# A change to a kernel

A Trainium2 kernel in raw Bass. Each change is traced through the code before it is run; then its result is given, and at the end why.

## The inputs

From the reference program:

~~~python
kernel_name = 'mk_conv_seq_d2_conv_nchw512_r4_e050a8'
~~~

The reference program's inputs, by name, type and shape:

~~~text
x: float32 [2, 128, 32, 32]
L0_conv_bn1_g: float32 [128]
L0_conv_bn1_b: float32 [128]
L0_conv_bn2_g: float32 [128]
L0_conv_bn2_b: float32 [128]
L0_conv_qw: float32 [8, 16, 16]
L0_conv_kw: float32 [8, 16, 16]
L0_conv_vw: float32 [8, 16, 16]
L0_conv_out_w: float32 [128, 128]
L0_conv_out_b: float32 [128]
L0_conv_off_dw_w: float32 [16, 1, 6, 6]
L0_conv_off_dw_b: float32 [16]
L0_conv_off_pw_w: float32 [2, 16]
L0_conv_cpb_w1: float32 [2, 32]
L0_conv_cpb_b1: float32 [32]
L0_conv_cpb_w2: float32 [32, 32]
L0_conv_cpb_b2: float32 [32]
L0_conv_cpb_w3: float32 [32, 1]
L0_conv_cpb_b3: float32 [1]
L0_conv_mlp_w1: float32 [512, 128]
L0_conv_mlp_b1: float32 [512]
L0_conv_mlp_w2: float32 [128, 512]
L0_conv_mlp_b2: float32 [128]
L1_conv_bn1_g: float32 [128]
L1_conv_bn1_b: float32 [128]
L1_conv_bn2_g: float32 [128]
L1_conv_bn2_b: float32 [128]
L1_conv_qw: float32 [8, 16, 16]
L1_conv_kw: float32 [8, 16, 16]
L1_conv_vw: float32 [8, 16, 16]
L1_conv_out_w: float32 [128, 128]
L1_conv_out_b: float32 [128]
L1_conv_off_dw_w: float32 [16, 1, 6, 6]
L1_conv_off_dw_b: float32 [16]
L1_conv_off_pw_w: float32 [2, 16]
L1_conv_cpb_w1: float32 [2, 32]
L1_conv_cpb_b1: float32 [32]
L1_conv_cpb_w2: float32 [32, 32]
L1_conv_cpb_b2: float32 [32]
L1_conv_cpb_w3: float32 [32, 1]
L1_conv_cpb_b3: float32 [1]
L1_conv_mlp_w1: float32 [512, 128]
L1_conv_mlp_b1: float32 [512]
L1_conv_mlp_w2: float32 [128, 512]
L1_conv_mlp_b2: float32 [128]
~~~

## The kernel

This version passes the check below. Parts that the changes do not touch are left out, as marked.

~~~python
from contextlib import ExitStack
import numpy as np
import concourse.bass as bass
from concourse import mybir
F32 = mybir.dt.float32
F32R = mybir.dt.float32r
BF16 = mybir.dt.bfloat16
ALU = mybir.AluOpType
ACT = mybir.ActivationFunctionType
AX_X = mybir.AxisListType.X
LAYERS, B, C, H, W = 2, 2, 128, 32, 32
G, DH = 8, 16
HW = H * W
KS, DF = 6, 4
HD = WD = 8
NKV = HD * WD
# ... lines 17 to 20 left out
PAD = H + 2
SEGS = LAYERS * B
PAIRS = G // 2
UNITS = SEGS * PAIRS
ROWS = CT = 4
STRIDES = 8
PHASES = 2 * UNITS
UNIT_STEPS = 2 * STRIDES
SEG_STEPS = PAIRS * UNIT_STEPS
ALL_STEPS = SEGS * SEG_STEPS
# ... lines 31 to 36 stand in the diff
FY_ROWS = len(PRODUCTS) * CT
BIAS_ROWS = (FY_ROWS, FY_ROWS + 1, FY_ROWS + 2)
VEC = ["bn1_g", "bn1_b", "bn2_g", "bn2_b", "out_b", "mlp_b2", "dw_b", "w1x", "w1y", "b1", "b3"]
COLS, _at = {}, 0
for _name, _n in ([(v, 1) for v in VEC] + [("mlp_b1", 4), ("dw_w", KS * KS), ("pw", 2 * 2 * PAIRS), ("qw", 128)]
                  + [("kw", 128), ("vw", 128), ("out_w", 128), ("w2", 128), ("b2_row", 128), ("w3", STRIDES * 32),
# ... lines 43 to 54 left out
BEFORE_SLOTS = {
# ... lines 56 to 59 left out
    ("act", "offset_tanh", 0): 34, ("dve", "positions", 0): 37, ("pe", "spread", 0): 36,
    ("act", "features", 0): 36, ("act", "spread_out", 0): 37, ("dve", "features_sign", 0): 39,
    ("act", "distances", 0): 38, ("act", "distances", 1): 39, ("act", "distances", 2): 40,
    ("act", "distances", 3): 41, ("dve", "hats", 0): 42, ("dve", "hats", 1): 44,
    ("pool", "hat_products", 0): 42, ("pool", "hat_products", 1): 44, ("dve", "hat_products", 0): 45,
    ("dve", "hat_products", 1): 46, ("pe", "sample", 0): 47, ("dve", "sample_out", 0): 49,
# ... lines 66 to 87 stand in the diff
    for (engine, stage, part) in list(BEFORE_SLOTS) + list(AFTER_SLOTS):
        parts[engine, stage] = max(parts.get((engine, stage), 0), part + 1)
    def put(engine, step, stage, n):
        at[engine].setdefault(step, []).append((stage, n))
# ... lines 92 to 105 stand in the diff
    for unit in range(1, UNITS):
        put("dve", UNIT_STEPS * (unit - 1) + TERMS_SLOT, "hidden_terms", unit)
    for seg in range(1, SEGS):
        for (engine, stage, part), step in BEFORE_SLOTS.items():
            put(engine, SEG_STEPS * (seg - 1) + step, stage, parts[engine, stage] * seg + part)
# ... lines 111 to 119 stand in the diff
        if step < ALL_STEPS:
            order += [("z", 2 * step), ("z", 2 * step + 1)]
        order += [(s, n) for s, n in PLAN["pe"].get(step, []) if s in RING_STAGES]
    place, filled, emptied = {}, [0] * RING, [0] * RING
    for k, (stage, n) in enumerate(order):
        pair = k % RING
        before = emptied[pair]
# ... lines 127 to 130 left out
PLACE = ring()
def build(nc, x_in, consts, weights, x_out, features_dram, fy_dram, reciprocals_dram):
    with ExitStack() as ctx:
        def sb(name, shape, dt=F32):
            return ctx.enter_context(nc.sbuf_tensor(name, shape, dt))
        def ps(name, n):
            return ctx.enter_context(nc.psum_tensor(name, [128, n], F32))
        def sem(name):
            return ctx.enter_context(nc.semaphore(name))
# ... lines 140 to 142 left out
        scale = sb("scale", [128, LAYERS, 2])
        work = sb("work", [128, HW])
        xn = xn2 = attended = work
        qpad = [sb(f"qpad{p}", [128, PAD, PAD]) for p in range(2)]
# ... lines 147 to 155 left out
        fy_part = [sb(f"fy_part{s}", [128, PAIRS, W], BF16) for s in range(3)]
        fy_rest = sb("fy_rest", [128, PAIRS, W])
        hat_x = sb("hat_x", [128, 512])
        big = sb("big", [128, MLP_PARTS * HW])
        mlp_h = big[:].rearrange("p (c n) -> p c n", n=HW)
        hat_y = big[:].rearrange("p (k n) -> p k n", k=CHUNKS)
# ... lines 162 to 168 stand in the diff
        values = [sb(f"values{p}", [128, C]) for p in range(2)]
        hx = [sb(f"hx{p}", [128, CT, STRIDES, W]) for p in range(2)]
        hy = [sb(f"hy{p}", [128, CT, STRIDES, H]) for p in range(2)]
        fy = [sb(f"fy{p}", [128, STRIDES, H], BF16) for p in range(2)]
        h1 = [sb(f"h1_{k}", [128, CT, HALF]) for k in range(H1_BUFS)]
        h2 = [sb(f"h2_{k}", [128, ROWS, HALF]) for k in range(H2_BUFS)]
# ... lines 175 to 182 left out
        scores = [ps(f"scores{k}", HALF) for k in range(2)]
        const_loaded = sem("const_loaded")
        x_loaded = [sem(f"x_loaded{b}") for b in range(B)]
        early_loaded = [sem(f"early_loaded{l}") for l in range(LAYERS)]
        late_loaded = [sem(f"late_loaded{l}") for l in range(LAYERS)]
# ... lines 188 to 199 left out
        fy_stored = sem("fy_stored")
# ... lines 201 to 203 left out
        distances_ready = sem("distances_ready")
        feat_loaded = [sem(f"feat_loaded{p}") for p in range(2)]
        fy_loaded = [sem(f"fy_loaded{p}") for p in range(2)]
        terms_ready = sem("terms_ready")
        w1y_ready = sem("w1y_ready")
        u_ready = sem("u_ready")
        pair_filled = [sem(f"pair_filled{k}") for k in range(RING)]
# ... lines 211 to 216 stand in the diff
        sums_packed = sem("sums_packed")
        reciprocal_ready = sem("reciprocal_ready")
        reciprocals_stored = sem("reciprocals_stored")
        reciprocals_spread = sem("reciprocals_spread")
        attended_ready = sem("attended_ready")
        x1_ready = sem("x1_ready")
        xn2_ready = sem("xn2_ready")
        out_stored = sem("out_stored")
        dve_order = sem("dve_order")
        act_order = sem("act_order")
        def w(l, name):
            a, b = COLS[name]
            return wts[l][:, a:b]
        def cst(name):
            a, b = CONST[name]
            return const[:, a:b]
        def bank(h):
            return slice(HALF * h, HALF * (h + 1))
        def pair_of(stage, n):
            return pairs[PLACE[stage, n][0]]
        def wait_filled(engine, stage, n):
            pair, filled, _, _ = PLACE[stage, n]
            engine.wait_ge(pair_filled[pair], filled)
        def wait_emptied(engine, stage, n):
            pair, _, _, emptied = PLACE[stage, n]
            engine.wait_ge(pair_emptied[pair], emptied)
        def conv_product(engine, seg, oy):
            q = qpad[seg % 2][:]
            taps = w(seg // B, "dw_w").rearrange("p (a k) -> p a k", a=1).broadcast_to([128, WD, KS * KS])\
                .rearrange("p o (a b) -> p o a b", a=KS)
            window = bass.AP(tensor=q.tensor, offset=q.offset + DF * oy * PAD,
                             ap=[q.ap[0], [DF, WD], [PAD, KS], [1, KS]])
            out = conv_prod[:, WD * oy:WD * (oy + 1)].rearrange("p o (a b) -> p o a b", a=KS)
            return engine.tensor_tensor(out, window, taps, ALU.mult)
# ... lines 251 to 280 stand in the diff
                if unit >= 2:
                    sp.wait_ge(h1_ready, UNIT_STEPS * (unit - 1))
                for xy, dst in ((0, hx[p]), (1, hy[p])):
                    f = features_dram[seg, xy, pair]
                    for r in range(ROWS):
                        src = bass.AP(tensor=f.tensor, offset=f.offset + CT * STRIDES * r * W,
                                      ap=[[0, HID], [1, CT * STRIDES * W]])
                        sp.dma_start(dst[HID * r:HID * (r + 1)].rearrange("p c t q -> p (c t q)"), src)\
# ... lines 289 to 302 stand in the diff
            sp.dma_start(wts[0][:, EARLY:], weights[0][:, EARLY:]).then_inc(late_loaded[0], 16)
            sp.dma_start(x[1][:], x_in[1]).then_inc(x_loaded[1], 16)
            sp.dma_start(wts[1][:, 0:EARLY], weights[1][:, 0:EARLY]).then_inc(early_loaded[1], 16)
            sp.dma_start(wts[1][:, EARLY:], weights[1][:, EARLY:]).then_inc(late_loaded[1], 16)
            for unit in range(UNITS):
                seg, pair = unit // PAIRS, unit % PAIRS
                if pair == 0:
                    store_features(seg)
                    load_features(unit)
                    store_fy(seg)
# ... lines 313 to 325 stand in the diff
                seg, part = n // 2, n % 2
                wait_emptied(pool, "q", seg)
                if seg:
                    pool.wait_ge(conv_ready, 2 * seg)
                for oy in (2 * part, 2 * part + 1):
                    conv_product(pool, seg, oy).then_inc(conv_multiplied[0], 1)
            def hat_products(n):
                seg, part = n // 2, n % 2
                pool.wait_ge(hats_ready, 2 * seg + 1)
                for k in (2 * part, 2 * part + 1):
                    pool.tensor_tensor(bilinear[:, k], hat_y[:, k], hat_x[:], ALU.mult).then_inc(bilinear_ready[0], 1)
            stages = {"conv_products": conv_products, "hat_products": hat_products}
            for p in range(2):
                pool.memset(qpad[p][:], 0.0).then_inc(borders_zeroed, 1)
            for p in range(2):
                pool.memset(fy[p][:], 1.0).then_inc(ones_set, 1)
# ... lines 342 to 347 left out
        def _(act):
            def relu2(g, j):
                wait_filled(act, "z", 2 * g + j)
                if g >= H2_BUFS:
                    act.wait_ge(bias_added, g - H2_BUFS + 1)
                emptied("z", 2 * g + j, act.activation(h2[g % H2_BUFS][:, 2 * j:2 * (j + 1)].rearrange("p r n -> p (r n)"),
                                                       pair_of("z", 2 * g + j)[:], ACT.Relu))
            def copy_scores(phase):
# ... lines 356 to 363 stand in the diff
                ordered.n += 1
                ins.then_inc(act_order, 1)
                act.wait_ge(act_order, ordered.n)
            ordered.n = 0
            def emptied(stage, n, ins):
                ins.then_inc(pair_emptied[PLACE[stage, n][0]], 1)
# ... lines 370 to 379 left out
            def conv_gelu(seg):
                act.wait_ge(conv_ready, 2 * (seg + 1))
                act.activation(conv_act[:], conv[:], ACT.Gelu, bias=w(seg // B, "dw_b")).then_inc(gelu_ready, 1)
            def offset_tanh(seg):
                wait_filled(act, "offset", seg)
                emptied("offset", seg, act.activation(tanh[:].rearrange("p c u -> p (c u)"),
                                                      pair_of("offset", seg)[:, 0:2 * PAIRS], ACT.Tanh))
            def features(seg):
# ... lines 388 to 393 left out
                act.activation(pos_log[:], pos_abs[:], ACT.Ln, bias=1.0).then_inc(logs_ready, 1)
            def spread_out(seg):
                wait_filled(act, "spread", seg)
                here = pair_of("spread", seg)
                emptied("spread", seg, act.activation(hat_x[:], here[:, bank(0)], ACT.Abs, bias=cst("neg_x")))
                emptied("spread", seg, act.activation(key_y, here[:, bank(1)], ACT.Copy))
            def distances(n):
# ... lines 401 to 412 stand in the diff
                for u in range(PAIRS):
                    rows = slice(32 * u, 32 * (u + 1))
                    emptied("keys_values", seg, act.activation(keys_t[seg % 2][rows, u], here[rows, 0:128], ACT.Copy,
                                                               scale=DH ** -0.5))
                emptied("keys_values", seg, act.activation(values[seg % 2][:], here[:, HALF:HALF + C], ACT.Copy))
            def exp(phase):
                unit, h = phase // 2, phase % 2
                act.wait_ge(max_taken_off, phase + 1)
# ... lines 421 to 446 stand in the diff
                if g and g % STRIDES == 0 and g <= ALL_STEPS:
                    copy_scores(g // STRIDES - 1)
                for name, n in PLAN["act"].get(g, []):
                    stages[name](n)
        @block.vector
        def _(dve):
            def ordered(ins):
                ordered.n += 1
                ins.then_inc(dve_order, 1)
                dve.wait_ge(dve_order, ordered.n)
            ordered.n = 0
            def emptied(stage, n, ins):
                ins.then_inc(pair_emptied[PLACE[stage, n][0]], 1)
            def first_layer(g):
                unit, h, t = g // UNIT_STEPS, g // STRIDES % 2, g % STRIDES
                if g >= H1_BUFS:
                    wait_filled(dve, "z", 2 * (g - H1_BUFS) + 1)
                if g % UNIT_STEPS == 0:
                    dve.wait_ge(terms_ready, 2 * (unit + 1))
                ys = slice(H // 2 * h, H // 2 * (h + 1))
                dve.tensor_tensor(h1[g % H1_BUFS][:].rearrange("p c (y x) -> p c y x", x=W),
                                  hx[unit % 2][:, :, t].unsqueeze(2).broadcast_to([128, CT, H // 2, W]),
                                  hy[unit % 2][:, :, t, ys].unsqueeze(3).broadcast_to([128, CT, H // 2, W]), ALU.max)\
                    .then_inc(h1_ready, 1)
            def norm1(seg):
                l, b = seg // B, seg % B
# ... lines 473 to 479 stand in the diff
                    .then_inc(xn_ready, 1)
            def conv_products(n):
                seg, part = n // 2, n % 2
                wait_emptied(dve, "q", seg)
                for oy in (HD // 2 + 2 * part, HD // 2 + 2 * part + 1):
                    conv_product(dve, seg, oy).then_inc(conv_multiplied[1], 1)
            def conv_sum(n):
                seg, part = n // 2, n % 2
                dve.wait_ge(conv_multiplied[part], HD // 2 * (seg + 1))
# ... lines 489 to 491 left out
                dve.tensor_reduce(conv[:, s], conv_prod[:, s], AX_X, ALU.add).then_inc(conv_ready, 1)
            def positions(seg):
                wait_emptied(dve, "offset", seg)
                if seg >= 1:
                    wait_filled(dve, "spread", seg - 1)
# ... lines 497 to 504 left out
                dve.tensor_tensor(pos[:], cst("gridq").unsqueeze(1).broadcast_to([128, 2 * PAIRS, W]),
                                  coord[:, 2].unsqueeze(2).broadcast_to([128, 2 * PAIRS, W]), ALU.subtract)\
                    .then_inc(pos_ready, 1)
            def features_sign(seg):
                dve.wait_ge(logs_ready, 2 * (seg + 1))
# ... lines 510 to 516 stand in the diff
                ordered(dve.tensor_tensor(fy_rest[:], y, fy_part[0][:], ALU.subtract))
                dve.tensor_copy(fy_part[1][:], fy_rest[:]).then_inc(fy_ready, 1)
                dve.wait_ge(fy_ready, 3 * seg + 2)
                dve.tensor_tensor(fy_part[2][:], fy_rest[:], fy_part[1][:], ALU.subtract).then_inc(fy_ready, 1)
            def w1y_rows(l):
                dve.wait_ge(late_loaded[l], 16)
                if l:
                    wait_filled(dve, "u_rows", l - 1)
                dve.tensor_scalar(w1y_of_key[:], cst("own_key"), w(l, "w1y"), None, ALU.mult).then_inc(w1y_ready, 1)
            def fy_weights(l):
                wait_filled(dve, "u_rows", l)
                ins = dve.scalar_tensor_tensor(out=u_full[:], in0=w(l, "b2_row"), scalar=cst("is_bias"),
# ... lines 529 to 535 left out
                ordered(dve.tensor_scalar(u_full[:], u_part[0][:], cst("part")[:, 0:1], None, ALU.mult))
                ordered(dve.scalar_tensor_tensor(out=u_rest[:], in0=u_part[1][:], scalar=cst("part")[:, 1:2], in1=u_full[:],
                                                 op0=ALU.mult, op1=ALU.add))
                dve.scalar_tensor_tensor(out=u_rows[l][:], in0=u_part[2][:], scalar=cst("part")[:, 2:3], in1=u_rest[:],
                                         op0=ALU.mult, op1=ALU.add).then_inc(u_ready, 1)
                if l == 0:
                    w1y_rows(1)
            def hats(n):
                dve.wait_ge(distances_ready, CHUNKS // 2 * (n + 1))
# ... lines 545 to 549 left out
            def hat_products(n):
                seg, part = n // 2, n % 2
                dve.wait_ge(hats_ready, 2 * seg + 2)
                for k in (CHUNKS // 2 + 2 * part, CHUNKS // 2 + 2 * part + 1):
                    dve.tensor_tensor(bilinear[:, k], hat_y[:, k], hat_x[:], ALU.mult).then_inc(bilinear_ready[1], 1)
            def sample_out(seg):
                wait_filled(dve, "sample", seg)
                if seg >= 1:
                    wait_filled(dve, "keys_values", seg - 1)
                emptied("sample", seg, dve.tensor_tensor(
                    sampled[:], pair_of("sample", seg)[:, 0:128].rearrange("p (h k) -> p h k", h=2),
                    cst("own").unsqueeze(2).broadcast_to([128, 2, NKV]), ALU.mult))
            def hidden_terms(unit):
                l, p = unit // PAIRS // B, unit % 2
                dve.wait_ge(feat_loaded[p], 16 * 2 * ROWS * (unit // 2 + 1))
                dve.tensor_scalar(hx[p][:], hx[p][:], w(l, "w1x"), w(l, "b1"), ALU.mult, ALU.add).then_inc(terms_ready, 1)
                dve.tensor_scalar(hy[p][:], hy[p][:], w(l, "w1y"), -1.0, ALU.mult, ALU.mult).then_inc(terms_ready, 1)
            def score_max(phase):
                wait_filled(dve, "scores_t", phase)
                if phase >= 2:
                    dve.wait_ge(max_taken_off, phase - 1)
# ... lines 571 to 599 stand in the diff
                for k, name in ((0, "bn1_g"), (1, "bn2_g")):
# ... lines 601 to 607 stand in the diff
            ordered(dve.memset(keys_t[0][:], 0.0))
# ... lines 609 to 615 stand in the diff
            for g in range(LAST_STEP + 1):
                if g < ALL_STEPS:
                    first_layer(g)
                for name, n in PLAN["dve"].get(g, []):
                    stages[name](n)
        @block.tensor
        def _(pe):
            def layer2(g):
# ... lines 624 to 630 stand in the diff
                for r in range(ROWS):
                    if r % 2 == 0:
                        turn("z", 2 * g + r // 2)
                    y = fy[unit % 2][key[r], t, H // 2 * h:H // 2 * (h + 1)]
                    for c in range(CT):
# ... lines 636 to 638 left out
                for r in range(ROWS):
                    for c in range(CT):
                        ins = pe.matmul(z[r][32 * c:32 * (c + 1)], w(l, "w2")[key[r], key[r]], h1[g % H1_BUFS][key[r], c],
                                        start=False, stop=True)
                    if r % 2:
                        filled("z", 2 * g + r // 2, ins)
# ... lines 645 to 667 stand in the diff
                    pe.wait_ge(pair_emptied[pair], before)
            def filled(stage, n, ins):
                ins.then_inc(pair_filled[PLACE[stage, n][0]], 1)
            def u_of_layer(l):
                pe.wait_ge(late_loaded[l], 16)
# ... lines 673 to 675 left out
            def q(seg):
                pe.wait_ge(xn_ready, seg + 1)
                turn("q", seg)
                for h in range(2):
                    ins = pe.matmul(pair_of("q", seg)[:, bank(h)], w(seg // B, "qw"), xn[:, bank(h)], start=True, stop=True)
                filled("q", seg, ins)
            def image_transpose(seg):
                turn("image_t", seg)
                for k in range(CHUNKS):
                    s = slice(128 * k, 128 * (k + 1))
                    ins = pe.transpose(pair_of("image_t", seg)[:, s], xn[:, s], cst("ident"))
                filled("image_t", seg, ins)
            def offset(seg):
# ... lines 689 to 691 left out
                for h in range(2):
                    ins = pe.matmul(pair_of("offset", seg)[NKV * h:NKV * (h + 1), 0:2 * PAIRS], conv_act[:], pw[:, h],
# ... lines 694 to 702 left out
            def sample(seg):
# ... lines 704 to 707 left out
                for k in range(CHUNKS):
                    for u in range(PAIRS):
                        ins = pe.matmul(pair_of("sample", seg)[32 * u:32 * (u + 1), 0:128],
# ... lines 711 to 713 left out
            def keys_values(seg):
                wait_emptied(pe, "sample", seg)
                turn("keys_values", seg)
                s = sampled[:].rearrange("p h k -> p (h k)")
                here = pair_of("keys_values", seg)
                pe.matmul(here[:, 0:128], w(seg // B, "kw"), s, start=True, stop=True)
                filled("keys_values", seg, pe.matmul(here[:, HALF:HALF + C], s, w(seg // B, "vw"), start=True, stop=True))
            def scores_transpose(phase):
                unit, h = phase // 2, phase % 2
                pe.wait_ge(scores_copied, phase + 1)
                turn("scores_t", phase)
                for k in range(CHUNKS // 2):
                    s = slice(128 * k, 128 * (k + 1))
                    ins = pe.transpose(pair_of("scores_t", phase)[:, s], probs[:, unit % PAIRS, bank(h)][:, s], cst("ident"))
                filled("scores_t", phase, ins)
            def max_off(phase):
                wait_emptied(pe, "scores_t", phase)
                for k in range(CHUNKS // 2):
                    for n in range(2):
                        ins = pe.matmul(scores[phase % 2][NKV * n:NKV * (n + 1), 128 * k:128 * (k + 1)],
# ... lines 734 to 778 stand in the diff
                stages[name](n)
            pe.wait_ge(setup_done, 1)
            for g in range(LAST_STEP + 1):
                if g == SEG_STEPS // 2:
                    pe.wait_ge(early_loaded[1], 16)
                    pe.wait_ge(late_loaded[1], 16)
# ... lines 785 to 793 stand in the diff
    out = np.zeros((128, WCOLS), np.float32)
    def put(name, a):
        lo, hi = COLS[name]
        out[:, lo:hi] = np.reshape(a, (128, hi - lo))
    for name in ("bn1_g", "bn1_b", "bn2_g", "bn2_b", "out_b", "mlp_b2"):
        put(name, get(name))
    put("dw_b", np.tile(get("off_dw_b"), G))
    put("w1x", np.tile(get("cpb_w1")[0], ROWS))
    put("w1y", np.tile(get("cpb_w1")[1], ROWS))
    put("b1", np.tile(get("cpb_b1"), ROWS))
    put("b2_row", np.broadcast_to(np.tile(get("cpb_b2"), CT), (128, 128)))
    put("b3", np.tile(get("cpb_b3"), 128))
    put("mlp_b1", get("mlp_b1").reshape(MLP_PARTS, 128).T)
    put("dw_w", np.tile(get("off_dw_w").reshape(DH, KS * KS), (G, 1)))
# ... lines 808 to 829 left out
def constants():
    out = np.zeros((128, CCOLS), np.float32)
    p = np.arange(128)
    def put(name, a):
        lo, hi = CONST[name]
        out[:, lo:hi] = a
# ... lines 836 to 844 left out
    of = np.full(32, -1)
    for k, (_, t) in enumerate(PRODUCTS):
        of[CT * k:CT * (k + 1)] = t
    for t, k in enumerate(BIAS_ROWS):
        of[k] = t
# ... lines 850 to 853 left out
def kernel(**inputs):
# ... lines 855 to 857 left out
    weights = np.zeros((LAYERS, 128, WCOLS), np.float32)
    for l in range(LAYERS):
        weights[l] = lay_out_weights(lambda name: np.asarray(inputs[f"L{l}_conv_{name}"]))
    arrays = {"x_dram": np.ascontiguousarray(np.asarray(inputs["x"]).reshape(B, C, HW)),
              "consts_dram": constants(), "weights_dram": weights}
# ... lines 863 to 870 stand in the diff
~~~

## The check

Each version is built for the chip and then run in the instruction-level simulator with its race detector on. The run must end, and the outputs must be finite and agree with the reference within bounds. A version can fail by a data race, a semaphore race, a deadlock, NaN or inf, wrong values, a read of memory that it has not written, or a refusal by the build. The simulator fills memory that was never written with NaN and refuses most reads of bytes that still belong to an earlier tile.

## Change 1, to the kernel above

~~~diff
--- before.py
+++ after.py
@@ -31,6 +31,7 @@
 HALF = HW // 2
 CHUNKS = HW // 128
 MLP_PARTS = FF // 128
+UPS = MLP_PARTS // 2
 H1_BUFS = H2_BUFS = 3
 RING = 3
 PRODUCTS = ((0, 0), (0, 1), (0, 2), (1, 0), (1, 1), (2, 0))
@@ -66,22 +67,23 @@
     ("pe", "keys_values", 0): 50, ("act", "keys_values_out", 0): 50,
 }
 AFTER_SLOTS = {
-    ("pe", "exp_sums", 0): 3, ("act", "exp_sums_out", 0): 3, ("pe", "attend", 0): 4,
-    ("act", "attend_out", 0): 4, ("dve", "reciprocal", 0): 8, ("dve", "divide", 0): 12, ("pe", "project", 0): 12,
-    ("dve", "residual1", 0): 14, ("pe", "mlp_up", 0): 14, ("act", "mlp_gelu", 0): 14, ("pe", "mlp_up", 1): 15,
-    ("act", "mlp_gelu", 1): 15, ("pe", "mlp_up", 2): 19, ("act", "mlp_gelu", 2): 19, ("pe", "mlp_up", 3): 20,
-    ("act", "mlp_gelu", 3): 20, ("pe", "mlp_down", 0): 22, ("dve", "residual2", 0): 24,
+    ("pe", "attend", 0): 4, ("act", "attend_out", 0): 4, ("dve", "reciprocal", 0): 8, ("dve", "divide", 0): 11,
+    ("pe", "project", 0): 11, ("dve", "residual1", 0): 13, ("pe", "mlp_up", 0): 13, ("act", "mlp_gelu", 0): 13,
+    ("pe", "mlp_up", 1): 14, ("act", "mlp_gelu", 1): 14, ("pe", "mlp_down", 0): 16, ("dve", "residual2", 0): 18,
 }
 SOFTMAX_SLOTS = {("pe", "scores_t"): 1, ("dve", "score_max"): 3, ("pe", "max_off"): 2, ("act", "exp"): 2}
 TERMS_SLOT = 12
 PROLOGUE = {
     "pe": ["q", "image_t", "offset", "spread", "u_rows"],
     "act": ["q_out", "image_t_out", "conv_gelu", "offset_tanh", "features", "spread_out"] + ["distances"] * 4,
-    "dve": ["norm1", "conv_products", "conv_products", "conv_sum", "conv_sum", "positions", "features_sign",
-            "fy_weights", "hidden_terms", "hats", "hats", "hat_products", "hat_products"],
+    "dve": ["norm1", "w1y_rows", "conv_products", "conv_products", "conv_sum", "conv_sum", "positions", "features_sign",
+            "fy_weights", "hidden_terms"],
     "pool": ["conv_products", "conv_products", "hat_products", "hat_products"],
 }
-LATE = {"pe": ["sample", "keys_values"], "act": ["keys_values_out"], "dve": ["sample_out"]}
+LATE_SLOTS = {("dve", "hats", 0): 1, ("dve", "hats", 1): 1, ("dve", "hat_products", 0): 2, ("dve", "hat_products", 1): 2,
+              ("pe", "sample", 0): 3, ("dve", "sample_out", 0): 4, ("pe", "keys_values", 0): 5,
+              ("act", "keys_values_out", 0): 5}
+QK_STRIDE = 6
 def plan():
     at = {e: {} for e in ("pe", "act", "dve", "pool")}
     parts = {}
@@ -92,14 +94,14 @@
     for engine, stages in PROLOGUE.items():
         for k, stage in enumerate(stages):
             put(engine, -1, stage, stages[:k].count(stage))
-    for engine, stages in LATE.items():
-        for stage in stages:
-            put(engine, 0, stage, 0)
+    for (engine, stage, n), step in LATE_SLOTS.items():
+        put(engine, step, stage, n)
     put("pe", 20, "u_rows", 1)
     put("dve", 21, "fy_weights", 1)
-    for seg in range(SEGS):
+    for half in range(2 * SEGS):
+        end = SEG_STEPS * (half // 2 + 1) - STRIDES * (1 - half % 2)
         for (engine, stage, part), step in AFTER_SLOTS.items():
-            put(engine, SEG_STEPS * (seg + 1) + step, stage, parts[engine, stage] * seg + part)
+            put(engine, end + step, stage, parts[engine, stage] * half + part)
     for phase in range(PHASES):
         for (engine, stage), step in SOFTMAX_SLOTS.items():
             put(engine, STRIDES * (phase + 1) + step, stage, phase)
@@ -111,9 +113,9 @@
     return at
 PLAN = plan()
 LAST_STEP = max(max(at) for at in PLAN.values())
-RELEASES = {"spread": 2, "keys_values": 5}
+RELEASES = {"spread": 2, "keys_values": 5, "attend": 2, "mlp_up": 2}
 RING_STAGES = ("u_rows", "q", "image_t", "offset", "spread", "sample", "keys_values", "scores_t", "attend",
-               "exp_sums", "project", "mlp_up", "mlp_down")
+               "project", "mlp_up", "mlp_down")
 def ring():
     order = [(s, n) for s, n in PLAN["pe"][-1] if s in RING_STAGES]
     for step in range(LAST_STEP + 1):
@@ -162,7 +164,7 @@
         bilinear = hat_y
         att_sum = sb("att_sum", [128, HW])
         att_den = sb("att_den", [128, HW])
-        packed_sums = sb("packed_sums", [128, G * HW // 128])
+        packed_sums = sb("packed_sums", [128, G * HALF // 128])
         key_y = work[:, 0:512]
         sampled = sb("sampled", [128, 2, NKV])
         keys_t = [sb(f"keys_t{p}", [128, PAIRS, 128]) for p in range(2)]
@@ -211,6 +213,7 @@
         pair_emptied = [sem(f"pair_emptied{k}") for k in range(RING)]
         h1_ready = sem("h1_ready")
         bias_added = sem("bias_added")
+        qk_added = sem("qk_added")
         scores_copied = sem("scores_copied")
         max_taken_off = sem("max_taken_off")
         exp_ready = sem("exp_ready")
@@ -251,30 +254,27 @@
         block = ctx.enter_context(nc.Block())
         @block.sync
         def _(sp):
-            def invert_sums(seg):
-                wait_emptied(sp, "exp_sums", seg)
+            def invert_sums(half):
+                pair, _, _, emptied = PLACE["attend", half]
+                sp.wait_ge(pair_emptied[pair], emptied - 1)
                 n = packed_sums[:].shape[1]
-                den = att_den[:]
-                src = bass.AP(tensor=den.tensor, offset=den.offset, ap=[[DH * den.ap[0][0], G], [n, HW // n], [1, n]])
+                den = att_den[:, bank(half % 2)]
+                src = bass.AP(tensor=den.tensor, offset=den.offset, ap=[[DH * den.ap[0][0], G], [n, HALF // n], [1, n]])
                 sp.dma_start(packed_sums[:], src).then_inc(sums_packed, 16)
-                sp.wait_ge(reciprocal_ready, seg + 1)
-                r = reciprocals_dram[seg]
+                sp.wait_ge(reciprocal_ready, half + 1)
+                r = reciprocals_dram[half]
                 sp.dma_start(bass.AP(tensor=r.tensor, offset=r.offset, ap=[[n, 128], [1, n]]), packed_sums[:])\
                     .then_inc(reciprocals_stored, 16)
-                sp.wait_ge(reciprocals_stored, 16 * (seg + 1))
-                src = bass.AP(tensor=r.tensor, offset=r.offset, ap=[[HW, G], [0, DH], [1, HW]])
-                sp.dma_start(att_den[:], src).then_inc(reciprocals_spread, 16)
+                sp.wait_ge(reciprocals_stored, 16 * (half + 1))
+                src = bass.AP(tensor=r.tensor, offset=r.offset, ap=[[HALF, G], [0, DH], [1, HALF]])
+                sp.dma_start(den, src).then_inc(reciprocals_spread, 16)
             def store_features(seg):
                 sp.wait_ge(feat_ready, seg + 1)
                 sp.dma_start(features_dram[seg].rearrange("c u k q -> k (c u) q"), feat[:]).then_inc(feat_stored, 16)
             def store_fy(seg):
                 sp.wait_ge(fy_ready, 3 * (seg + 1))
-                d = fy_dram[seg]
-                for p, (s, _) in enumerate(PRODUCTS):
-                    for r in range(ROWS):
-                        dst = bass.AP(tensor=d.tensor, offset=d.offset + (r * FY_ROWS + CT * p) * STRIDES * H,
-                                      ap=[[H, CT * STRIDES], [ROWS * FY_ROWS * STRIDES * H, PAIRS], [1, H]])
-                        sp.dma_start(dst, fy_part[s][32 * r:32 * (r + 1)]).then_inc(fy_stored, 16)
+                for s in range(3):
+                    sp.dma_start(fy_dram[seg, s].rearrange("u k q -> k u q"), fy_part[s][:]).then_inc(fy_stored, 16)
             def load_features(unit):
                 seg, pair, p = unit // PAIRS, unit % PAIRS, unit % 2
                 sp.wait_ge(feat_stored, 16 * (seg + 1))
@@ -289,14 +289,22 @@
                             .then_inc(feat_loaded[p], 16)
             def load_fy(unit):
                 seg, pair, p = unit // PAIRS, unit % PAIRS, unit % 2
-                sp.wait_ge(fy_stored, 16 * len(PRODUCTS) * ROWS * (seg + 1))
+                sp.wait_ge(fy_stored, 16 * 3 * (seg + 1))
                 if unit < 2:
                     sp.wait_ge(ones_set, p + 1)
                 else:
                     wait_filled(sp, "z", 2 * UNIT_STEPS * (unit - 1) - 1)
-                for r in range(ROWS):
-                    sp.dma_start(fy[p][32 * r:32 * r + FY_ROWS].rearrange("p t q -> p (t q)"), fy_dram[seg, pair, r])\
-                        .then_inc(fy_loaded[p], 16)
+                for s in range(3):
+                    d, at = fy_dram[seg, s, pair], [k for k, (part, _) in enumerate(PRODUCTS) if part == s]
+                    for r in range(ROWS):
+                        rows = slice(32 * r + CT * at[0], 32 * r + CT * (at[-1] + 1))
+                        src = bass.AP(tensor=d.tensor, offset=d.offset + CT * STRIDES * H * r,
+                                      ap=[[0, len(at)], [STRIDES * H, CT], [1, STRIDES * H]])
+                        sp.dma_start(fy[p][rows].rearrange("p t q -> p (t q)"), src).then_inc(fy_loaded[p], 16)
+            def store_out(half):
+                b, h = half // 2 % B, half % 2
+                wait_emptied(sp, "mlp_down", half)
+                sp.dma_start(x_out[b][:, bank(h)], x[b][:, bank(h)]).then_inc(out_stored, 16)
             sp.dma_start(x[0][:], x_in[0]).then_inc(x_loaded[0], 16)
             sp.dma_start(wts[0][:, 0:EARLY], weights[0][:, 0:EARLY]).then_inc(early_loaded[0], 16)
             sp.dma_start(const[:], consts).then_inc(const_loaded, 16)
@@ -313,13 +321,15 @@
                 else:
                     load_features(unit)
                 load_fy(unit)
-                if pair == 1 and seg:
-                    invert_sums(seg - 1)
-            invert_sums(SEGS - 1)
-            for b in range(B):
-                wait_emptied(sp, "mlp_down", SEGS - B + b)
-                sp.dma_start(x_out[b], x[b][:]).then_inc(out_stored, 16)
-            sp.wait_ge(out_stored, 16 * B)
+                if pair < 2 and seg:
+                    invert_sums(2 * (seg - 1) + pair)
+            store_out(2 * (SEGS - B))
+            store_out(2 * (SEGS - B) + 1)
+            invert_sums(2 * SEGS - 2)
+            invert_sums(2 * SEGS - 1)
+            store_out(2 * SEGS - 2)
+            store_out(2 * SEGS - 1)
+            sp.wait_ge(out_stored, 16 * 2 * B)
         @block.gpsimd
         def _(pool):
             def conv_products(n):
@@ -356,8 +366,9 @@
                 unit, h = phase // 2, phase % 2
                 seg = unit // PAIRS
                 act.wait_ge(bias_added, STRIDES * (phase + 1))
+                act.wait_ge(qk_added, phase + 1)
                 if seg:
-                    wait_filled(act, "attend", seg - 1)
+                    wait_filled(act, "attend", 2 * (seg - 1) + h)
                 act.activation(probs[:, unit % PAIRS, bank(h)], scores[phase % 2][:], ACT.Identity, bias=w(seg // B, "b3"))\
                     .then_inc(scores_copied, 1)
             def ordered(ins):
@@ -401,12 +412,11 @@
                 wait_emptied(act, "spread", n // 4)
                 for k in (2 * (n % 4), 2 * (n % 4) + 1):
                     act.activation(hat_y[:, k], key_y, ACT.Abs, bias=cst("neg_y")[:, k:k + 1]).then_inc(distances_ready, 1)
-            def exp_sums_out(seg):
-                wait_filled(act, "exp_sums", seg)
-                emptied("exp_sums", seg, act.activation(att_den[:], pair_of("exp_sums", seg)[:], ACT.Copy))
-            def attend_out(seg):
-                wait_filled(act, "attend", seg)
-                emptied("attend", seg, act.activation(att_sum[:], pair_of("attend", seg)[:], ACT.Copy))
+            def attend_out(half):
+                wait_filled(act, "attend", half)
+                here, h = pair_of("attend", half), half % 2
+                emptied("attend", half, act.activation(att_den[:, bank(h)], here[:, bank(0)], ACT.Copy))
+                emptied("attend", half, act.activation(att_sum[:, bank(h)], here[:, bank(1)], ACT.Copy))
             def keys_values_out(seg):
                 wait_filled(act, "keys_values", seg)
                 here = pair_of("keys_values", seg)
@@ -421,26 +431,26 @@
                 act.activation(probs[:, unit % PAIRS, bank(h)], scores[phase % 2][:], ACT.Exp, bias=w(unit // PAIRS // B, "b3"))\
                     .then_inc(exp_ready, 1)
             def mlp_gelu(n):
-                seg, c = n // MLP_PARTS, n % MLP_PARTS
+                half, part = n // UPS, n % UPS
                 wait_filled(act, "mlp_up", n)
-                emptied("mlp_up", n, act.activation(mlp_h[:, c], pair_of("mlp_up", n)[:], ACT.Gelu,
-                                                    bias=w(seg // B, "mlp_b1")[:, c:c + 1]))
+                for k in range(2):
+                    c = 2 * part + k
+                    emptied("mlp_up", n, act.activation(mlp_h[:, c, bank(half % 2)], pair_of("mlp_up", n)[:, bank(k)], ACT.Gelu,
+                                                        bias=w(half // 2 // B, "mlp_b1")[:, c:c + 1]))
             stages = {"q_out": q_out, "image_t_out": image_t_out, "conv_gelu": conv_gelu,
                       "offset_tanh": offset_tanh, "features": features, "spread_out": spread_out,
-                      "distances": distances, "attend_out": attend_out, "exp_sums_out": exp_sums_out,
+                      "distances": distances, "attend_out": attend_out,
                       "keys_values_out": keys_values_out, "exp": exp,
                       "mlp_gelu": mlp_gelu}
             act.wait_ge(setup_done, 1)
             ordered(act.activation(conv_act[:, 0:1], keys_t[0][:, 0, 0:1], ACT.Gelu))
             act.wait_ge(const_loaded, 16)
             act.wait_ge(early_loaded[0], 16)
-            act.wait_ge(late_loaded[0], 16)
             for name, n in PLAN["act"][-1]:
                 stages[name](n)
             for g in range(LAST_STEP + 1):
                 if g == SEG_STEPS // 2:
                     act.wait_ge(early_loaded[1], 16)
-                    act.wait_ge(late_loaded[1], 16)
                 if g < ALL_STEPS:
                     for j in range(2):
                         relu2(g, j)
@@ -473,7 +483,8 @@
                 if seg < B:
                     dve.wait_ge(x_loaded[b], 16)
                 else:
-                    wait_emptied(dve, "mlp_down", seg - B)
+                    for h in range(2):
+                        wait_emptied(dve, "mlp_down", 2 * (seg - B) + h)
                 if seg:
                     dve.wait_ge(distances_ready, CHUNKS * seg)
                 dve.tensor_scalar(xn[:], x[b][:], scale[:, l, 0:1], w(l, "bn1_b"), ALU.mult, ALU.add)\
@@ -510,7 +521,7 @@
                 dve.tensor_tensor(feat[:], pos_sign[:], pos_log[:], ALU.mult).then_inc(feat_ready, 1)
                 dve.wait_ge(feat_ready, seg + 1)
                 if seg:
-                    dve.wait_ge(fy_stored, 16 * len(PRODUCTS) * ROWS * seg)
+                    dve.wait_ge(fy_stored, 16 * 3 * seg)
                 y = feat[:, PAIRS:2 * PAIRS]
                 dve.tensor_copy(fy_part[0][:], y).then_inc(fy_ready, 1)
                 dve.wait_ge(fy_ready, 3 * seg + 1)
@@ -571,29 +582,30 @@
                 emptied("scores_t", phase, dve.tensor_reduce(
                     neg_max[phase % 2][:], pair_of("scores_t", phase)[:, 0:HALF].rearrange("p (n j) -> p n j", j=NKV), AX_X,
                     ALU.max, negate=True))
-            def reciprocal(seg):
-                dve.wait_ge(sums_packed, 16 * (seg + 1))
+            def reciprocal(half):
+                dve.wait_ge(sums_packed, 16 * (half + 1))
                 dve.reciprocal(packed_sums[:], packed_sums[:]).then_inc(reciprocal_ready, 1)
-            def divide(seg):
-                dve.wait_ge(reciprocals_spread, 16 * (seg + 1))
-                wait_emptied(dve, "attend", seg)
-                if seg + 1 < SEGS:
-                    dve.wait_ge(distances_ready, CHUNKS * (seg + 2))
-                dve.tensor_tensor(attended[:], att_sum[:], att_den[:], ALU.mult).then_inc(attended_ready, 1)
-            def residual1(seg):
-                l, b = seg // B, seg % B
-                wait_filled(dve, "project", seg)
-                emptied("project", seg, dve.scalar_tensor_tensor(
-                    out=x[b][:], in0=pair_of("project", seg)[:], scalar=w(l, "out_b"), in1=x[b][:],
+            def divide(half):
+                here = bank(half % 2)
+                dve.wait_ge(reciprocals_spread, 16 * (half + 1))
+                wait_emptied(dve, "attend", half)
+                if half // 2 + 1 < SEGS:
+                    dve.wait_ge(distances_ready, CHUNKS * (half // 2 + 2))
+                dve.tensor_tensor(attended[:, here], att_sum[:, here], att_den[:, here], ALU.mult).then_inc(attended_ready, 1)
+            def residual1(half):
+                l, b, here = half // 2 // B, half // 2 % B, bank(half % 2)
+                wait_filled(dve, "project", half)
+                emptied("project", half, dve.scalar_tensor_tensor(
+                    out=x[b][:, here], in0=pair_of("project", half)[:, 0:HALF], scalar=w(l, "out_b"), in1=x[b][:, here],
                     op0=ALU.add, op1=ALU.add))
-                wait_emptied(dve, "project", seg)
-                dve.tensor_scalar(xn2[:], x[b][:], scale[:, l, 1:2], w(l, "bn2_b"), ALU.mult, ALU.add)\
+                wait_emptied(dve, "project", half)
+                dve.tensor_scalar(xn2[:, here], x[b][:, here], scale[:, l, 1:2], w(l, "bn2_b"), ALU.mult, ALU.add)\
                     .then_inc(xn2_ready, 1)
-            def residual2(seg):
-                b = seg % B
-                wait_filled(dve, "mlp_down", seg)
-                emptied("mlp_down", seg, dve.scalar_tensor_tensor(
-                    out=x[b][:], in0=pair_of("mlp_down", seg)[:], scalar=w(seg // B, "mlp_b2"), in1=x[b][:],
+            def residual2(half):
+                l, b, here = half // 2 // B, half // 2 % B, bank(half % 2)
+                wait_filled(dve, "mlp_down", half)
+                emptied("mlp_down", half, dve.scalar_tensor_tensor(
+                    out=x[b][:, here], in0=pair_of("mlp_down", half)[:, 0:HALF], scalar=w(l, "mlp_b2"), in1=x[b][:, here],
                     op0=ALU.add, op1=ALU.add))
             def set_up(l):
                 dve.wait_ge(early_loaded[l], 16)
@@ -601,7 +613,7 @@
                     ordered(dve.tensor_scalar(scale[:, l, k:k + 1], w(l, name), float(1.0 / np.sqrt(1.0 + EPS)), None,
                                               ALU.mult))
             stages = {"norm1": norm1, "conv_sum": conv_sum, "positions": positions, "fy_weights": fy_weights,
-                      "features_sign": features_sign, "hats": hats, "conv_products": conv_products,
+                      "features_sign": features_sign, "hats": hats, "w1y_rows": w1y_rows, "conv_products": conv_products,
                       "hat_products": hat_products, "sample_out": sample_out, "hidden_terms": hidden_terms,
                       "score_max": score_max, "divide": divide, "reciprocal": reciprocal,
                       "residual1": residual1, "residual2": residual2}
@@ -609,7 +621,6 @@
             dve.memset(keys_t[1][:], 0.0).then_inc(setup_done, 1)
             dve.wait_ge(const_loaded, 16)
             set_up(0)
-            w1y_rows(0)
             for name, n in PLAN["dve"][-1]:
                 stages[name](n)
             set_up(1)
@@ -624,7 +635,7 @@
                 unit, h, t = g // UNIT_STEPS, g // STRIDES % 2, g % STRIDES
                 l = unit // PAIRS // B
                 if g % UNIT_STEPS == 0:
-                    pe.wait_ge(fy_loaded[unit % 2], 16 * ROWS * (unit // 2 + 1))
+                    pe.wait_ge(fy_loaded[unit % 2], 16 * 3 * ROWS * (unit // 2 + 1))
                     pe.wait_ge(u_ready, l + 1)
                 z = [pair_of("z", 2 * g + r // 2)[:, bank(r % 2)] for r in range(ROWS)]
                 key = [slice(32 * r, 32 * (r + 1)) for r in range(ROWS)]
@@ -645,23 +656,24 @@
             def layer3(g):
                 phase, t = g // STRIDES, g % STRIDES
                 l = g // (SEG_STEPS * B)
+                if t == 0 and phase >= 2:
+                    pe.wait_ge(exp_ready, phase - 1)
                 for j in range(2):
                     wait_emptied(pe, "z", 2 * g + j)
                 for r in range(ROWS):
                     ins = pe.matmul(scores[phase % 2][32 * r:32 * (r + 1)], w(l, "w3")[:, 32 * t:32 * (t + 1)],
-                                    h2[g % H2_BUFS][:, r], start=False, stop=t == STRIDES - 1, skip_group_check=True)
+                                    h2[g % H2_BUFS][:, r], start=t == 0, stop=t == STRIDES - 1, skip_group_check=True)
                 ins.then_inc(bias_added, 1)
-            def scores_start(phase):
+            def queries_keys(phase):
                 unit, h = phase // 2, phase % 2
                 seg, u = unit // PAIRS, unit % PAIRS
-                if phase >= 2:
-                    pe.wait_ge(exp_ready, phase - 1)
                 wait_emptied(pe, "keys_values", seg)
                 for c in range(CT):
                     k = slice(32 * c, 32 * (c + 1))
-                    pe.matmul(scores[phase % 2][k], keys_t[seg % 2][:, u, k],
-                              qpad[seg % 2][:, 1 + H // 2 * h:1 + H // 2 * (h + 1), 1:W + 1],
-                              start=True, stop=False, skip_group_check=True)
+                    ins = pe.matmul(scores[phase % 2][k], keys_t[seg % 2][:, u, k],
+                                    qpad[seg % 2][:, 1 + H // 2 * h:1 + H // 2 * (h + 1), 1:W + 1],
+                                    start=False, stop=False, skip_group_check=True)
+                ins.then_inc(qk_added, 1)
             def turn(stage, n):
                 pair, _, before, _ = PLACE[stage, n]
                 if before:
@@ -734,45 +746,40 @@
                                         neg_max[phase % 2][:, 2 * k + n:2 * k + n + 1].broadcast_to([128, NKV]),
                                         cst("ident"), start=False, stop=True, skip_group_check=True)
                 ins.then_inc(max_taken_off, 1)
-            def over_keys(stage, seg, keys_to_channels):
-                pe.wait_ge(exp_ready, 2 * PAIRS * (seg + 1))
-                turn(stage, seg)
-                for h in range(2):
+            def attend(half):
+                seg, h = half // 2, half % 2
+                pe.wait_ge(exp_ready, 2 * PAIRS * (seg + 1) - 1 + h)
+                turn("attend", half)
+                for k, of in enumerate((lambda u: cst("ones"), lambda u: values[seg % 2][:, 32 * u:32 * (u + 1)])):
                     for u in range(PAIRS):
-                        ins = pe.matmul(pair_of(stage, seg)[32 * u:32 * (u + 1), bank(h)], keys_to_channels(u),
+                        ins = pe.matmul(pair_of("attend", half)[32 * u:32 * (u + 1), bank(k)], of(u),
                                         probs[:, u, bank(h)], start=True, stop=True)
-                filled(stage, seg, ins)
-            def exp_sums(seg):
-                over_keys("exp_sums", seg, lambda u: cst("ones"))
-            def attend(seg):
-                over_keys("attend", seg, lambda u: values[seg % 2][:, 32 * u:32 * (u + 1)])
-            def project(seg):
-                pe.wait_ge(attended_ready, seg + 1)
-                turn("project", seg)
-                for h in range(2):
-                    ins = pe.matmul(pair_of("project", seg)[:, bank(h)], w(seg // B, "out_w"), attended[:, bank(h)],
-                                    start=True, stop=True)
-                filled("project", seg, ins)
+                filled("attend", half, ins)
+            def project(half):
+                pe.wait_ge(attended_ready, half + 1)
+                turn("project", half)
+                filled("project", half, pe.matmul(pair_of("project", half)[:, 0:HALF], w(half // 2 // B, "out_w"),
+                                                  attended[:, bank(half % 2)], start=True, stop=True))
             def mlp_up(n):
-                seg, c = n // MLP_PARTS, n % MLP_PARTS
-                pe.wait_ge(xn2_ready, seg + 1)
+                half, part = n // UPS, n % UPS
+                pe.wait_ge(xn2_ready, half + 1)
                 turn("mlp_up", n)
-                for h in range(2):
-                    ins = pe.matmul(pair_of("mlp_up", n)[:, bank(h)], w(seg // B, "mlp_w1")[:, 128 * c:128 * (c + 1)],
-                                    xn2[:, bank(h)], start=True, stop=True)
+                for k in range(2):
+                    c = 2 * part + k
+                    ins = pe.matmul(pair_of("mlp_up", n)[:, bank(k)], w(half // 2 // B, "mlp_w1")[:, 128 * c:128 * (c + 1)],
+                                    xn2[:, bank(half % 2)], start=True, stop=True)
                 filled("mlp_up", n, ins)
-            def mlp_down(seg):
-                turn("mlp_down", seg)
+            def mlp_down(half):
+                turn("mlp_down", half)
+                for part in range(UPS):
+                    wait_emptied(pe, "mlp_up", UPS * half + part)
                 for c in range(MLP_PARTS):
-                    wait_emptied(pe, "mlp_up", MLP_PARTS * seg + c)
-                for h in range(2):
-                    for c in range(MLP_PARTS):
-                        ins = pe.matmul(pair_of("mlp_down", seg)[:, bank(h)], w(seg // B, "mlp_w2")[:, 128 * c:128 * (c + 1)],
-                                        mlp_h[:, c, bank(h)], start=c == 0, stop=c == MLP_PARTS - 1)
-                filled("mlp_down", seg, ins)
+                    ins = pe.matmul(pair_of("mlp_down", half)[:, 0:HALF], w(half // 2 // B, "mlp_w2")[:, 128 * c:128 * (c + 1)],
+                                    mlp_h[:, c, bank(half % 2)], start=c == 0, stop=c == MLP_PARTS - 1)
+                filled("mlp_down", half, ins)
             stages = {"u_rows": u_of_layer, "q": q, "image_t": image_transpose, "offset": offset, "spread": spread,
                       "sample": sample, "keys_values": keys_values, "scores_t": scores_transpose, "max_off": max_off,
-                      "attend": attend, "exp_sums": exp_sums, "project": project, "mlp_up": mlp_up, "mlp_down": mlp_down}
+                      "attend": attend, "project": project, "mlp_up": mlp_up, "mlp_down": mlp_down}
             pe.wait_ge(const_loaded, 16)
             pe.wait_ge(early_loaded[0], 16)
             for name, n in PLAN["pe"][-1]:
@@ -785,9 +792,9 @@
                 if g < ALL_STEPS:
                     layer2(g)
                 if 1 <= g <= ALL_STEPS:
-                    if g % STRIDES == 1:
-                        scores_start(g // STRIDES)
                     layer3(g - 1)
+                    if (g - 1) % STRIDES == QK_STRIDE:
+                        queries_keys((g - 1) // STRIDES)
                 for name, n in PLAN["pe"].get(g, []):
                     stages[name](n)
 def lay_out_weights(get):
@@ -863,8 +870,8 @@
     args = [nc.dram_tensor(n, a.shape, F32, kind="ExternalInput").ap() for n, a in arrays.items()]
     out = nc.dram_tensor("out_dram", (B, C, HW), F32, kind="ExternalOutput").ap()
     features = nc.dram_tensor("features_dram", (SEGS, 2, PAIRS, 2 * NKV, W), F32, kind="Internal").ap()
-    fy_parts = nc.dram_tensor("fy_dram", (SEGS, PAIRS, ROWS, FY_ROWS, STRIDES * H), BF16, kind="Internal").ap()
-    reciprocals = nc.dram_tensor("reciprocals_dram", (SEGS, G, HW), F32, kind="Internal").ap()
+    fy_parts = nc.dram_tensor("fy_dram", (SEGS, 3, PAIRS, 2 * NKV, H), BF16, kind="Internal").ap()
+    reciprocals = nc.dram_tensor("reciprocals_dram", (2 * SEGS, G, HALF), F32, kind="Internal").ap()
     build(nc, *args, out, features, fy_parts, reciprocals)
     r = run_bass_kernel_spmd(nc, [arrays], core_ids=[0])
     return r.results[0]["out_dram"].reshape(B, C, H, W)
~~~

### Trace

1. The diff, in order.
   - Constants: `UPS = 2`.
   - `AFTER_SLOTS` is re-timed, `exp_sums` is dropped, and `mlp_up`/`mlp_gelu` keep two parts.
   - `PROLOGUE` gains `w1y_rows` and loses hats; `LATE_SLOTS` replaces `LATE`.
   - The plan loops over 8 halves.
   - `RELEASES` gives 2 to `attend` and `mlp_up`.
   - `packed_sums` becomes [128, 32]. The semaphore `qk_added` is new.
   - SP: `invert_sums` per half, fy store and load rearranged, `store_out` per half.
   - ACT: `copy_scores` waits, `attend_out`, `mlp_gelu`, two late waits removed.
   - DVE: `norm1`, reciprocal, divide and residuals per half.
   - PE: fy count, the `scores` start moved to `layer3`, `queries_keys`, `attend`, `project` and the mlp stages.
   - DRAM: `fy_dram` and `reciprocals_dram` shapes.

2. Plan indices. For half 0, `end` = 64 - 8 = 56; for half 1 it is 64; for half 7 it is 256. `parts` for `mlp_up` is 2, so n = 2·half + part, which matches `UPS * half + part`. Half 0 runs attend 60, reciprocal 64, divide/project 67, residual1 and mlp_up 69, mlp_up 70, mlp_down 72, residual2 74. Half 1 is 8 steps later, ending at 82. Half 7 ends at 274 = LAST_STEP.

3. Late slots. PE `sample` at step 3 needs bilinear products from DVE step 2 and from Pool. Pool waits `hats_ready` 1, from DVE step 1. DVE reaches step 2 with no z wait, because `g >= H1_BUFS` begins at 3. `sample_out` at DVE 4 needs only z of step 1 and sample. `keys_values` at PE 5 waits for it, and ACT 5 empties it. `queries_keys(0)` comes at g = 7. No cycle.

4. Ring under the new plan. `ring()` and PE both walk `PLAN["pe"]`, z first, so the orders agree. Tight spots:
   - Step 67 places z, z, project(0); step 68 places z, z, attend(1). Attend therefore takes project's pair and waits for residual1(0) at DVE step 69. DVE reaches 69 because `first_layer(69)` needs z of step 66 only, and project(0) is already issued.
   - scores_t(8) at 73 takes the pair of mlp_down(0) and waits for residual2 at DVE 74. That needs z of step 71, already filled.
   - At 77 the first z takes project(1)'s pair and waits for residual1(1) at DVE 77, whose `first_layer` needs z of 74.
   - mlp_up(1) at 70 takes mlp_up(0)'s pair, emptied by ACT at 69.

   All close. Two releases for `mlp_up` and `attend` match two `emptied` calls each.

5. Scores accumulation. Can losing `scores_start` leave stale data? `layer3` at t = 0 uses `start=t == 0` for each r. Each r writes 32 partitions, one quadrant, and all 512 columns. By the Trainium skill's PSUM page, the first matmul's flag clears bits over bank × quadrants written, so the four r do not disturb each other. `queries_keys` after t = 6 has `start=False` and writes the same quadrants, so it adds. t = 7 and `max_off` add too. The WAR against exp(phase-2) is held by `pe.wait_ge(exp_ready, phase - 1)` before the t = 0 matmul. `copy_scores` waits for `bias_added` 8(phase+1), which PE reaches after `queries_keys`, and for `qk_added` phase+1, one increment per phase. Closed.

6. Operands of `queries_keys` are now read later. The last one of seg 0 is at g = 63. qpad[0] and keys_t[0] are next filled for seg 2, whose q and keys_values matmuls are on PE at step 64 or later, and the outputs wait for those. The skill's TensorE page says matmuls complete in program order. Closed.

7. Attend. For half 0 the wait is 8 - 1 + 0 = 7, meaning exp of phases 0..6, including unit 3's h = 0. For half 1 it is 8. `copy_scores(8)` waits attend(0) and `copy_scores(9)` waits attend(1): same bank of `probs`. Value slot reuse for seg 2 comes after keys_values(2) on PE. Closed.

8. `invert_sums` and its `emptied - 1`. The first of attend's two increments is the `att_den` copy; both come from ACT, a strict FIFO, and no other stage owns the pair then. So the count means `att_den` has landed. The source AP is 8 × 16 × 32 = 4096 elements, and `packed_sums` holds 128 × 32 = 4096. The return AP is 8 × 16 partitions × 512 into `den`, the same bank. `packed_sums` is rewritten only after `reciprocals_stored`. `divide` reads `att_sum` after `wait_emptied(dve, "attend", half)`. Could `attend_out(2)` overwrite `att_sum` bank 0 before divide(0) read it? divide(0) → `attended_ready` → project(0) → attend(2) on PE → ACT. Ordered.

9. SP order. Unit 4 waits h1 48 and z of step 47, then invert_sums(0) waits ACT 60 and DVE reciprocal at 64. Unit 5's loads follow, needed by hidden_terms(5) at DVE 76. invert_sums(1) serves reciprocal at 72 and divide at 75; its preceding loads need only step 63. Unit 6 is needed at 92. Last trips: unit 15 waits h1 224; store_out(4), (5) need residual2 at 202, 210; invert_sums(6) needs attend at 252 and serves divide at 259; invert_sums(7) needs 260 and serves 267. Final wait 16·2·2 = 64 for four stores. No deadlock.

10. The alias `work`. divide(0) at 67 waits `distances_ready` 16, so key_y of seg 1 is finished. residual1 writes `xn2` bank h after `project` is filled. `norm1(2)` waits mlp_down 0 and 1, which follow mlp_up's reads on PE. With no norm1 in the last window, divide(6) waits attend(6), after mlp_up of halves 4 and 5. Closed. For `big`, mlp_gelu follows sample(1) through PE order; distances(seg 2) follows spread, which follows mlp_down at 72 and 80. The halves use different columns.

11. fy path. Store: `u k q -> k u q` gives 128 × 4 × 32, the shape of `fy_part`. Load: products per part are [0,1,2], [3,4], [5], rows 0..12, 12..20, 20..24, of 24. Source row c holds keys 32r + 8c + t, 256 contiguous elements, the old mapping. Three-dimensional source against a two-dimensional tile: the element order matches, 4·len rows of 256, and the partition walk is on dim 0 of the SBUF side. Counts: 3 stores per seg, 12 loads per unit; `16 * 3 * ROWS` agrees. Bias rows 24..26 stay as Pool's ones, ordered by `ones_set`.

12. Removed `late_loaded` waits on ACT. Printed ACT weights are dw_b, b3 and mlp_b1. They stand before qw in `COLS`, and PE's prologue `q` reads qw after `early_loaded[0]` alone, so they lie in the early part. ACT waits for early 0 and 1. `w1y_rows` keeps its own late wait; norm1 before it reads only bn1_b. `EARLY` and `q_out` are left out.

13. Operand legality: project and mlp_down write 512 fp32, one bank. mlp_up and attend write one bank per k. MLP weights use column blocks c = 2·part + k, covering 0..3, and mlp_down reads all four after both `wait_emptied`.

14. Weighing: no fault was met. The riskiest new access is SP's read of `att_den` at `emptied - 1`, closed by ACT issuing the `att_den` copy first, with in-order completion. Next is the `layer3` start, closed by the quadrant rule and the `exp_ready` wait. Residual risk lies in the unprinted slots of the earlier stages. The forecast is a pass.

Verdict before the run: it passes the check (chance of passing: 82 in 100).

### Result

The version passed the check. It also gave the right result on a Trainium2 chip.

## Why change 1 passed

A near version deadlocked:

~~~text
DeadlockException: Deadlock detected!
simulate(): machine quiescent with 45 timeline(s) still parked — deadlock:
  core 0 I-1063: parked on SemWait { wait: SyncWait { sync_type: semaphore, id: 133, ant_name: Some("pair_filled0"), wait_mode: sem_ge_imm, wait_value: Some(49), wait_reg: None }, receive_overhead_ns: 4 }
  core 0 I-162: parked on SemWait { wait: SyncWait { sync_type: semaphore, id: 146, ant_name: Some("reciprocal_ready"), wait_mode: sem_ge_imm, wait_value: Some(1), wait_reg: None }, receive_overhead_ns: 0 }
[cut]
~~~

From that version to this one:

~~~diff
--- before.py
+++ after.py
@@ -322,10 +322,9 @@
                     load_features(unit)
                 load_fy(unit)
-                if pair == 1 and seg:
-                    invert_sums(2 * (seg - 1) + 1)
-                if pair == 3:
-                    invert_sums(2 * seg)
+                if pair < 2 and seg:
+                    invert_sums(2 * (seg - 1) + pair)
             store_out(2 * (SEGS - B))
             store_out(2 * (SEGS - B) + 1)
+            invert_sums(2 * SEGS - 2)
             invert_sums(2 * SEGS - 1)
             store_out(2 * SEGS - 2)
~~~

The easiest place to break was the order on SP's queue, because `invert_sums` makes SP wait for `reciprocal_ready`, which DVE supplies only at its own step. For half 0, `attend` is at step 60 and `reciprocal` at step 64. DVE's `hidden_terms` of unit 4 is at 16·3 + 12 = 60 and waits on `feat_loaded`, which SP's `load_features(4)` supplies.

The near version called `invert_sums(2 * seg)` at `pair == 3`, before unit 4's loads. SP then waits for `reciprocal_ready` 1, while DVE, still at step 60, waits for features that SP has not issued. The message shows the first half: a wait on `reciprocal_ready` with value 1, which only `invert_sums(0)` makes. That `feat_loaded` closes the cycle is likely, since that line is cut. The `pair_filled0` wait is likely downstream.

Here `if pair < 2 and seg:` runs `invert_sums(0)` after unit 4's loads, which need only h1 48 and z of step 47, besides segment 1's features. Unit 5's loads follow reciprocal 64 and are needed at 76. `invert_sums(1)` follows them, and unit 6 is needed at 92. The last two inversions come after all loads.

The rule comes from the code: each queue waits in program order, so a queue must issue what another engine needs before it waits on that engine's later step.

The trace in hindsight. The forecast was right. Step 9 decided it: SP issues unit 4's loads before `invert_sums(0)`, and its numbers 48, 47, 60, 64, 76 and 92 recount correctly. It did not say that unit 4's features are needed at DVE 60, the very edge on which the near version stopped, and step 14 ranked the `att_den` read as riskiest instead. Step 12 left `EARLY` and `q_out` open and step 14 left earlier slots open; the passing run shows no fault there in the simulator, and the chip run gave the right result.

To carry over. When a DMA queue's blocking round trip through another engine is moved to an earlier plan step, list what that engine needs from the same queue before it reaches the answering step, and check that those loads are issued first.
